# A change to a kernel

A Trainium2 kernel in raw Bass for eight cores. Each change is traced through the code before it is run; then its result is given, and at the end why.

## The inputs

From the reference program:

~~~python
kernel_name = 'mk_conv_preact_d1_conv_nchw128_79d41f'
_drawn_inputs = setup_inputs
def setup_inputs(seed: int = 0):
    np.random.seed(seed)
    _w = jnp.asarray
    def _rec_inputs():
        import jax
        import jax.numpy as jnp
        _gk = jax.random.key(seed)
        x = -8.268e-05 + 0.9999 * jax.random.normal(jax.random.fold_in(_gk, 1), (8, 128, 224, 224), jnp.float32)
        return x
    x = _rec_inputs()
    def _L0_conv_setup():
        import jax, jax.numpy as jnp
        import numpy as np
        WS = 7
        NUM_HEADS = 4
        key = jax.random.key(seed)
        k1, k2, k3 = jax.random.split(key, 3)
        B, C, H, W = (8, 128, 224, 224)
        x = jax.random.normal(k1, (B, C, H, W), dtype=jnp.float32)
        w_qkv = jax.random.normal(k2, (3 * C, C), dtype=jnp.float32) * C ** (-0.5)
        w_proj = jax.random.normal(k3, (C, C), dtype=jnp.float32) * C ** (-0.5)
        return {'x': x, 'w_qkv': w_qkv, 'w_proj': w_proj}
    _L0_conv_all = _L0_conv_setup()
    _L0_conv_in = {k: v for k, v in _L0_conv_all.items() if k in ('w_qkv', 'w_proj', )}
    del _L0_conv_all
    return {
        "x": x,
        "L0_conv_w_qkv": _L0_conv_in["w_qkv"],
        "L0_conv_w_proj": _L0_conv_in["w_proj"],
    }
def setup_inputs(seed=0):
    import zlib
    import numpy as np
    out = dict(_drawn_inputs(seed))
    spreads = {}
    factors = {}
    for name, (base, spread) in spreads.items():
        noise = np.random.default_rng([zlib.crc32(name.encode()), seed]).standard_normal(out[name].shape)
        drawn = base * np.exp(spread * noise) if base else spread * noise
        out[name] = jnp.asarray(drawn.astype(out[name].dtype))
    for name, factor in factors.items():
        out[name] = (out[name] * factor).astype(out[name].dtype)
    return out
~~~

## The kernel

This version passes the check below.

~~~python
import concourse.bass as bass
from concourse import mybir
from contextlib import ExitStack
FP32 = mybir.dt.float32
FP32R = mybir.dt.float32r
ALU = mybir.AluOpType
ACT = mybir.ActivationFunctionType
AX = mybir.AxisListType
WS = 7
N = WS * WS
NH = 4
GROUPS = 32
EPS = 1e-5
def window_attention_groupnorm_kernel(nc, x, w_qkv_t, w_proj_t, group_mean, out):
    P, PIXELS = x.shape
    C = P
    HD = C // NH
    SCALE = HD ** -0.5
    OCT = 8
    TOK = OCT * N
    UNIT = 2 * OCT
    UTOK = UNIT * N
    NUNIT = PIXELS // UTOK
    PAIRS = UNIT // 2
    PN = PAIRS * N
    HALF = P // 2
    UPS = 2
    STRIP = UPS * UTOK
    STRIPS = PIXELS // STRIP
    SLOTS = STRIPS // 2
    PIECES = STRIP // TOK
    COUNTS = PIXELS // TOK
    SLACK = HALF - N + 1
    BANK = 512
    ATTS, VALS = 4, 5
    assert NUNIT * UTOK == PIXELS and STRIPS * STRIP == PIXELS and STRIPS == 2 * SLOTS
    WARM_COUNT, WARM_COEF = 14, 12
    DEV, SPREAD, GROUP_STEPS = 1, 2, 4
    COEF_STEPS = 2
    ctx = ExitStack()
    with ctx:
        def sb(name, shape, dtype=FP32):
            return ctx.enter_context(nc.sbuf_tensor(name, shape, dtype))
        def pb(name, shape):
            return ctx.enter_context(nc.psum_tensor(name, shape, FP32))
        def sem(name):
            return ctx.enter_context(nc.semaphore(name))
        w_qkv = sb("w_qkv", [P, 3 * C])
        w_proj = sb("w_proj", [P, C])
        w_high = sb("w_high", [P, 2, C], FP32R)
        w_low = sb("w_low", [P, 2, C], FP32R)
        group = sb("group", [P, P])
        bn = sb("bn", [P, COUNTS, 6])
        mv = sb("mv", [P, 2])
        minus_mean = sb("minus_mean", [P, 1])
        dev = sb("dev", [P, 1])
        spread = sb("spread", [P, 1])
        gvar = sb("gvar", [P, 1])
        minus_half = sb("minus_half", [P, 1])
        coef = sb("coef", [P, 2])
        pixels = sb("pixels", [P, SLOTS, STRIP])
        xn = sb("xn", [P, 2, UNIT, HALF])
        xn_high = sb("xn_high", [P, 2, UTOK], FP32R)
        xn_low = sb("xn_low", [P, 2, UTOK], FP32R)
        keys = sb("keys", [P, 2, UTOK + SLACK])
        queries = sb("queries", [P, 2, UTOK])
        values = sb("values", [P, VALS, PAIRS, C])
        att = sb("att", [P, ATTS, NH, PN])
        smax = sb("smax", [P, PN])
        half = sb("half", [P, 2, PN])
        den = sb("den", [P, 2, PN])
        rden = sb("rden", [P, 2, PN])
        att_out = sb("att_out", [P, 2, PAIRS, 2, N])
        ps_s = pb("ps_scores", [P, NH, BANK])
        ps_o = pb("ps_out", [P, 2, BANK])
        ps_even = pb("ps_even", [P, BANK])
        ps_odd = pb("ps_odd", [P, BANK])
        GCOL = BANK - 1
        s_w = sem("weights_loaded")
        s_pad = sem("pads_set")
        s_x = [sem(f"strip_loaded{i}") for i in range(SLOTS)]
        s_piece = [sem(f"last_counted_octet_loaded{i}") for i in range(PIECES)]
        s_st = [sem(f"strip_stored{i}") for i in range(SLOTS)]
        s_bn = sem("strip_counted")
        s_mv = sem("channel_stats_ready")
        s_gm = sem("group_mean_in_psum")
        s_c = sem("group_steps_done")
        s_gv = sem("group_var_in_psum")
        s_cp = sem("coef_steps_done")
        s_wh = sem("weights_high_ready")
        s_wl = sem("weights_low_ready")
        s_xn = sem("unit_normalised")
        s_xh = sem("unit_high_ready")
        s_xl = sem("unit_low_ready")
        s_q_ps = sem("octet_q_in_psum")
        s_k_ps = sem("octet_k_in_psum")
        s_v_ps = sem("octet_v_in_psum")
        s_q = sem("octet_q_copied")
        s_k = sem("octet_k_copied")
        s_v = sem("octet_v_copied")
        s_s = sem("scores_in_psum")
        s_max = sem("max_ready")
        s_sub = sem("max_subtracted")
        s_e = sem("exp_ready")
        s_half = sem("half_sums_ready")
        s_den = sem("denominator_ready")
        s_r = sem("reciprocal_ready")
        s_att = sem("attention_ready")
        s_o_ps = sem("attended_in_psum")
        s_o = sem("attended_copied")
        s_p = sem("projected")
        s_res = sem("residual_added")
        def need(eng, semaphore, value):
            if value > 0:
                eng.wait_ge(semaphore, value)
        def plain(ap):
            return ap.bitcast(FP32)
        def octet_pixels(g):
            return pixels[:, g // PIECES % SLOTS, g % PIECES * TOK:(g % PIECES + 1) * TOK]
        def unit_pixels(u):
            return pixels[:, u // UPS % SLOTS, u % UPS * UTOK:(u % UPS + 1) * UTOK]
        def by_window(ap):
            return ap.rearrange("p (w n) -> p w n", n=N)
        def unit_tokens(u):
            return xn[:, u % 2, :, 0:N]
        counted = list(range(SLOTS, STRIPS)) + list(range(SLOTS))
        def loads_before(s):
            return (2 if s < SLOTS else 3) - (s % SLOTS == counted[-1])
        def steps(stages):
            offsets = [offset for _, offset in stages]
            for t in range(-max(offsets), NUNIT - min(offsets)):
                for stage, offset in stages:
                    if 0 <= t + offset < NUNIT:
                        stage(t + offset)
        block = ctx.enter_context(nc.Block())
        @block.sync
        def _(sp):
            def load(s):
                sp.dma_start(pixels[:, s % SLOTS, :],
                             x[:, s * STRIP:(s + 1) * STRIP]).then_inc(s_x[s % SLOTS], 16)
            for n, s in enumerate(counted[:-1]):
                need(sp, s_bn, n - SLOTS + 1)
                load(s)
                if n == 1:
                    sp.dma_start(w_qkv[:, :], w_qkv_t).then_inc(s_w, 16)
                    sp.dma_start(w_proj[:, :], w_proj_t).then_inc(s_w, 16)
                    sp.dma_start(group[:, :], group_mean).then_inc(s_w, 16)
            sp.wait_ge(s_bn, SLOTS)
            for o in range(PIECES):
                g = counted[-1] * PIECES + o
                sp.dma_start(octet_pixels(g), x[:, g * TOK:(g + 1) * TOK]).then_inc(s_piece[o], 16)
            for s in range(STRIPS - 1):
                sp.wait_ge(s_res, (s + 1) * UPS)
                sp.dma_start(out[:, s * STRIP:(s + 1) * STRIP],
                             pixels[:, s % SLOTS, :]).then_inc(s_st[s % SLOTS], 16)
                if 0 < s <= SLOTS:
                    sp.wait_ge(s_st[s - 1], 16)
                    load(s - 1 + SLOTS)
            for u in range(NUNIT - UPS, NUNIT):
                sp.wait_ge(s_res, u + 1)
                sp.dma_start(out[:, u * UTOK:(u + 1) * UTOK],
                             unit_pixels(u)).then_inc(s_st[SLOTS - 1], 16)
            for slot in range(SLOTS):
                sp.wait_ge(s_st[slot], 16 * (1 + (UPS if slot == SLOTS - 1 else 1)))
        @block.gpsimd
        def _(pool):
            pool.memset(xn[:, :, :, N:], 0.0).then_inc(s_pad, 1)
            pool.memset(keys[:, :, UTOK:], 0.0).then_inc(s_pad, 1)
            pool.memset(minus_half[:, :], -0.5).then_inc(s_pad, 1)
            pool.wait_ge(s_pad, 3)
            pool.wait_ge(s_c, GROUP_STEPS)
            pool.tensor_tensor(coef[:, 0:1], gvar[:, :], minus_half[:, :], ALU.pow).then_inc(s_cp, 1)
            pool.wait_ge(s_cp, 1)
            pool.tensor_tensor(coef[:, 1:2], minus_mean[:, :], coef[:, 0:1],
                               ALU.mult).then_inc(s_cp, 1)
            def low_part(u):
                if u == 0:
                    return
                pool.wait_ge(s_xl, u)
                pool.wait_ge(s_xn, u + 1)
                pool.wait_ge(s_xh, u + 1)
                need(pool, s_k_ps, 2 * (u - 1))
                pool.tensor_tensor(by_window(xn_low[:, u % 2, :]), unit_tokens(u),
                                   by_window(plain(xn_high[:, u % 2, :])),
                                   ALU.subtract).then_inc(s_xl, 1)
            def sum_halves(u):
                a = att[:, u % ATTS, :, :]
                pool.wait_ge(s_e, u + 1)
                need(pool, s_den, u)
                pool.tensor_tensor(half[:, :, :], a[:, 0:2, :], a[:, 2:4, :],
                                   ALU.add).then_inc(s_half, 1)
            def sum_heads(u):
                pool.wait_ge(s_half, u + 1)
                need(pool, s_r, u - 1)
                pool.tensor_tensor(den[:, u % 2, :], half[:, 0, :], half[:, 1, :],
                                   ALU.add).then_inc(s_den, 1)
            def normalise_attention(u):
                a = att[:, u % ATTS, :, :]
                pool.wait_ge(s_r, u + 1)
                pool.tensor_tensor(a, a, rden[:, u % 2, :].unsqueeze(1).broadcast_to([P, NH, PN]),
                                   ALU.mult).then_inc(s_att, 1)
            steps([(sum_halves, 0), (low_part, 3), (sum_heads, 0), (normalise_attention, -1)])
        @block.scalar
        def _(act):
            act.wait_ge(s_w, 48)
            act.activation(w_high[:, :, :].rearrange("p a c -> p (a c)"), w_qkv[:, 0:2 * C],
                           ACT.Copy).then_inc(s_wh, 1)
            act.wait_ge(s_cp, COEF_STEPS)
            def loaded(u):
                s = u // UPS
                act.wait_ge(s_x[s % SLOTS], 16 * loads_before(s))
            def normalise(u):
                if u == 0:
                    return
                loaded(u)
                act.wait_ge(s_xn, u)
                need(act, s_v_ps, 2 * (u - 1))
                act.activation(unit_tokens(u), by_window(unit_pixels(u)), ACT.Identity,
                               scale=coef[:, 0:1], bias=coef[:, 1:2]).then_inc(s_xn, 1)
            def high_part(u):
                loaded(u)
                need(act, s_k_ps, 2 * (u - 1))
                act.activation(xn_high[:, u % 2, :], unit_pixels(u), ACT.Identity,
                               scale=coef[:, 0:1], bias=coef[:, 1:2]).then_inc(s_xh, 1)
            def copy_q(u, o, ps):
                act.wait_ge(s_q_ps, 2 * u + o + 1)
                need(act, s_s, u - 1)
                act.activation(queries[:, u % 2, o * TOK:(o + 1) * TOK], ps[:, 0:TOK],
                               ACT.Copy).then_inc(s_q, 1)
            def copy_k(u, o, ps):
                act.wait_ge(s_k_ps, 2 * u + o + 1)
                need(act, s_s, u - 1)
                act.activation(keys[:, u % 2, o * TOK:(o + 1) * TOK], ps[:, 0:TOK],
                               ACT.Copy).then_inc(s_k, 1)
            def copy_v(u, o, ps):
                act.wait_ge(s_v_ps, 2 * u + o + 1)
                need(act, s_o_ps, u - VALS + 1)
                act.activation(values[:, u % VALS, o * PAIRS // 2:(o + 1) * PAIRS // 2, :],
                               ps[:, :].rearrange("p (a c) -> p a c", c=C), ACT.Copy).then_inc(s_v, 1)
            def copy_first_q(u):
                copy_q(u, 0, ps_even)
            def copy_first_k(u):
                copy_k(u, 0, ps_odd)
            def copy_first_v(u):
                copy_v(u, 0, ps_even)
            def copy_second_q(u):
                copy_q(u, 1, ps_odd)
            def copy_second_k(u):
                copy_k(u, 1, ps_even)
            def copy_second_v(u):
                copy_v(u, 1, ps_odd)
            def exp(u):
                a = att[:, u % ATTS, :, :]
                act.wait_ge(s_sub, u + 1)
                act.activation(a, a, ACT.Exp, scale=-SCALE).then_inc(s_e, 1)
            def copy_attended(u):
                act.wait_ge(s_o_ps, u + 1)
                need(act, s_p, u - 1)
                act.activation(att_out[:, u % 2, :, :, :].rearrange("p a j n -> p j a n"),
                               ps_o[:, :, 0:PN].rearrange("p j (a n) -> p j a n", n=N),
                               ACT.Copy).then_inc(s_o, 1)
            steps([(normalise, 1), (copy_first_v, 0), (copy_second_q, 0), (copy_attended, -4),
                   (copy_second_k, 0), (high_part, 2), (copy_second_v, 0), (exp, -1),
                   (copy_first_q, 1), (copy_first_k, 1)])
        @block.tensor
        def _(pe):
            def keep_warm(matmuls):
                for _ in range(matmuls):
                    pe.matmul(ps_odd[:, 0:2 * C], w_high[:, 0, :],
                              w_high[:, :, :].rearrange("p a c -> p (a c)"), start=True, stop=True)
            pe.wait_ge(s_wl, 1)
            pe.wait_ge(s_bn, STRIPS - 2)
            keep_warm(WARM_COUNT)
            pe.wait_ge(s_w, 48)
            pe.wait_ge(s_mv, 1)
            pe.matmul(ps_even[:, GCOL:GCOL + 1], group[:, :], mv[:, 0:1], start=True,
                      stop=True).then_inc(s_gm, 1)
            pe.wait_ge(s_c, SPREAD)
            pe.matmul(ps_even[:, GCOL:GCOL + 1], group[:, :], spread[:, :], start=True,
                      stop=True).then_inc(s_gv, 1)
            pe.wait_ge(s_pad, 3)
            keep_warm(WARM_COEF)
            pe.wait_ge(s_c, GROUP_STEPS)
            def three_passes(ps, w, u, o):
                high = xn_high[:, u % 2, o * TOK:(o + 1) * TOK]
                low = xn_low[:, u % 2, o * TOK:(o + 1) * TOK]
                pe.matmul(ps[:, 0:TOK], w_high[:, w, :], high, start=True, stop=False)
                pe.matmul(ps[:, 0:TOK], w_high[:, w, :], low, start=False, stop=False)
                return pe.matmul(ps[:, 0:TOK], w_low[:, w, :], high, start=False, stop=True)
            def project_v(u, o, ps):
                for a in range(PAIRS // 2):
                    w = o * OCT + 2 * a
                    mm = pe.matmul(ps[:, a * C:(a + 1) * C],
                                   xn[:, u % 2, w:w + 2, :].rearrange("p j n -> p (j n)"),
                                   w_qkv[:, 2 * C:3 * C], start=True, stop=True)
                return mm
            def first_q(u):
                pe.wait_ge(s_xl, u + 1)
                need(pe, s_k, 2 * u)
                three_passes(ps_even, 0, u, 0).then_inc(s_q_ps, 1)
            def first_k(u):
                need(pe, s_v, 2 * u)
                three_passes(ps_odd, 1, u, 0).then_inc(s_k_ps, 1)
            def first_v(u):
                pe.wait_ge(s_q, 2 * u + 1)
                project_v(u, 0, ps_even).then_inc(s_v_ps, 1)
            def second_q(u):
                pe.wait_ge(s_k, 2 * u + 1)
                three_passes(ps_odd, 0, u, 1).then_inc(s_q_ps, 1)
            def second_k(u):
                pe.wait_ge(s_v, 2 * u + 1)
                three_passes(ps_even, 1, u, 1).then_inc(s_k_ps, 1)
            def second_v(u):
                pe.wait_ge(s_q, 2 * u + 2)
                project_v(u, 1, ps_odd).then_inc(s_v_ps, 1)
            def scores(u):
                pe.wait_ge(s_q, 2 * u + 2)
                pe.wait_ge(s_k, 2 * u + 2)
                need(pe, s_sub, u)
                for a in range(PAIRS):
                    for j in range(2):
                        t = (2 * a + j) * N
                        for h in range(NH):
                            rows = slice(h * HD, (h + 1) * HD)
                            mm = pe.matmul(ps_s[j * HALF:(j + 1) * HALF, h, a * N:(a + 1) * N],
                                           keys[rows, u % 2, t:t + HALF],
                                           queries[rows, u % 2, t:t + N], start=True, stop=True)
                mm.then_inc(s_s, 1)
            def attend(u):
                pe.wait_ge(s_att, u + 1)
                pe.wait_ge(s_v, 2 * u + 2)
                need(pe, s_res, u)
                for a in range(PAIRS):
                    for j in range(2):
                        rows = slice(j * HALF, j * HALF + N)
                        for h in range(NH):
                            mm = pe.matmul(ps_o[h * HD:(h + 1) * HD, j, a * N:(a + 1) * N],
                                           values[rows, u % VALS, a, h * HD:(h + 1) * HD],
                                           att[rows, u % ATTS, h, a * N:(a + 1) * N],
                                           start=True, stop=True)
                mm.then_inc(s_o_ps, 1)
            def project(u):
                pe.wait_ge(s_o, u + 1)
                tokens = att_out[:, u % 2, :, :, :].rearrange("p a j n -> p (a j n)")
                for o in range(2):
                    mm = pe.matmul(ps_o[:, o, 0:TOK], w_proj[:, :],
                                   tokens[:, o * TOK:(o + 1) * TOK], start=True, stop=True)
                mm.then_inc(s_p, 1)
            steps([(first_q, 1), (scores, 0), (first_k, 1), (first_v, 1), (second_q, 1), (attend, -3),
                   (second_k, 1), (second_v, 1), (project, -3)])
        @block.vector
        def _(dve):
            dve.wait_ge(s_wh, 1)
            dve.tensor_tensor(w_low[:, :, :].rearrange("p a c -> p (a c)"), w_qkv[:, 0:2 * C],
                              plain(w_high[:, :, :]).rearrange("p a c -> p (a c)"),
                              ALU.subtract).then_inc(s_wl, 1)
            dve.wait_ge(s_pad, 3)
            for n, s in enumerate(counted):
                if n < STRIPS - 1:
                    dve.wait_ge(s_x[s % SLOTS], 16 * (n // SLOTS + 1))
                for o in range(PIECES):
                    if n == STRIPS - 1:
                        dve.wait_ge(s_piece[o], 16)
                    ins = dve.bn_stats(bn[:, n * PIECES + o, :], octet_pixels(s * PIECES + o))
                ins.then_inc(s_bn, 1)
            dve.wait_ge(s_bn, STRIPS)
            dve.bn_aggr(mv[:, :], bn[:, :, :].rearrange("p a t -> p (a t)")).then_inc(s_mv, 1)
            dve.wait_ge(s_mv, 1)
            dve.wait_ge(s_gm, 1)
            dve.tensor_tensor(dev[:, :], mv[:, 0:1], ps_even[:, GCOL:GCOL + 1],
                              ALU.subtract).then_inc(s_c, 1)
            dve.wait_ge(s_c, DEV)
            dve.scalar_tensor_tensor(spread[:, :], dev[:, :], dev[:, :], mv[:, 1:2], ALU.mult,
                                     ALU.add).then_inc(s_c, 1)
            dve.tensor_tensor(minus_mean[:, :], dev[:, :], mv[:, 0:1], ALU.subtract).then_inc(s_c, 1)
            dve.wait_ge(s_gv, 1)
            dve.tensor_scalar(gvar[:, :], ps_even[:, GCOL:GCOL + 1], EPS, None, ALU.add).then_inc(s_c, 1)
            dve.wait_ge(s_cp, COEF_STEPS)
            dve.tensor_scalar(unit_tokens(0), by_window(unit_pixels(0)), coef[:, 0:1], coef[:, 1:2],
                              ALU.mult, ALU.add).then_inc(s_xn, 1)
            dve.wait_ge(s_xn, 1)
            dve.wait_ge(s_xh, 1)
            dve.tensor_tensor(by_window(xn_low[:, 0, :]), unit_tokens(0),
                              by_window(plain(xn_high[:, 0, :])), ALU.subtract).then_inc(s_xl, 1)
            def max_of_heads(u):
                dve.wait_ge(s_s, u + 1)
                need(dve, s_sub, u)
                dve.tensor_reduce(smax[:, :], ps_s[:, :, 0:PN].rearrange("p h n -> p n h"), AX.X,
                                  ALU.max).then_inc(s_max, 1)
            def subtract_max(u):
                dve.wait_ge(s_max, u + 1)
                need(dve, s_o_ps, u - ATTS + 1)
                dve.tensor_tensor(att[:, u % ATTS, :, :],
                                  smax[:, :].unsqueeze(1).broadcast_to([P, NH, PN]),
                                  ps_s[:, :, 0:PN], ALU.subtract).then_inc(s_sub, 1)
            def reciprocal(u):
                dve.wait_ge(s_den, u + 1)
                need(dve, s_att, u - 1)
                dve.reciprocal(rden[:, u % 2, :], den[:, u % 2, :]).then_inc(s_r, 1)
            def add_residual(u):
                dve.wait_ge(s_p, u + 1)
                px = unit_pixels(u).rearrange("p (o t) -> p o t", o=2)
                dve.tensor_tensor(px, ps_o[:, :, 0:TOK], px, ALU.add).then_inc(s_res, 1)
            steps([(reciprocal, -2), (max_of_heads, 0), (subtract_max, 0), (add_residual, -3)])
def kernel(x, L0_conv_w_qkv, L0_conv_w_proj):
    import numpy as np
    import concourse.bacc as bacc
    from concourse.bass_utils import run_bass_kernel_spmd
    x = np.asarray(x)
    B, C, H, W = x.shape
    windows = x.reshape(B, C, H // WS, WS, W // WS, WS).transpose(0, 1, 2, 4, 3, 5)
    windows = np.ascontiguousarray(windows).reshape(B, C, H * W)
    size = C // GROUPS
    shared = {
        "w_qkv_t": np.ascontiguousarray(np.asarray(L0_conv_w_qkv).T),
        "w_proj_t": np.ascontiguousarray(np.asarray(L0_conv_w_proj).T),
        "group_mean": np.kron(np.eye(GROUPS, dtype=np.float32),
                              np.full((size, size), 1.0 / size, np.float32)),
    }
    maps = [{"x": windows[b], **shared} for b in range(B)]
    nc = bacc.Bacc("TRN2", target_bir_lowering=False, num_devices=B)
    args = [nc.dram_tensor(n, a.shape, FP32, kind="ExternalInput").ap() for n, a in maps[0].items()]
    out = nc.dram_tensor("out", windows.shape[1:], FP32, kind="ExternalOutput").ap()
    window_attention_groupnorm_kernel(nc, *args, out)
    r = run_bass_kernel_spmd(nc, maps, core_ids=list(range(B)))
    y = np.stack([r.results[b]["out"] for b in range(B)])
    y = y.reshape(B, C, H // WS, W // WS, WS, WS).transpose(0, 1, 2, 4, 3, 5)
    return np.ascontiguousarray(y).reshape(B, C, H, W)
~~~

## The check

Each version is built for the chip and then run in the instruction-level simulator with its race detector on. The run must end, and the outputs must be finite and agree with the reference within bounds. A version can fail by a data race, a semaphore race, a deadlock, NaN or inf, wrong values, a read of memory that it has not written, or a refusal by the build. The simulator fills memory that was never written with NaN and refuses most reads of bytes that still belong to an earlier tile.

## Change 1, to the kernel above

~~~diff
--- before.py
+++ after.py
@@ -32,7 +32,8 @@
     COUNTS = PIXELS // TOK
     SLACK = HALF - N + 1
     BANK = 512
-    ATTS, VALS = 4, 5
+    RING = 2
+    EXPS = 4
     assert NUNIT * UTOK == PIXELS and STRIPS * STRIP == PIXELS and STRIPS == 2 * SLOTS
     WARM_COUNT, WARM_COEF = 14, 12
     DEV, SPREAD, GROUP_STEPS = 1, 2, 4
@@ -49,6 +50,7 @@
         w_proj = sb("w_proj", [P, C])
         w_high = sb("w_high", [P, 2, C], FP32R)
         w_low = sb("w_low", [P, 2, C], FP32R)
+        bias = sb("bias", [P, 2])
         group = sb("group", [P, P])
         bn = sb("bn", [P, COUNTS, 6])
         mv = sb("mv", [P, 2])
@@ -64,8 +66,9 @@
         xn_low = sb("xn_low", [P, 2, UTOK], FP32R)
         keys = sb("keys", [P, 2, UTOK + SLACK])
         queries = sb("queries", [P, 2, UTOK])
-        values = sb("values", [P, VALS, PAIRS, C])
-        att = sb("att", [P, ATTS, NH, PN])
+        values = sb("values", [P, RING, PAIRS, C])
+        expd = sb("expd", [P, EXPS, NH, PN])
+        att = sb("att", [P, RING, NH, PN])
         smax = sb("smax", [P, PN])
         half = sb("half", [P, 2, PN])
         den = sb("den", [P, 2, PN])
@@ -89,15 +92,12 @@
         s_cp = sem("coef_steps_done")
         s_wh = sem("weights_high_ready")
         s_wl = sem("weights_low_ready")
-        s_xn = sem("unit_normalised")
+        s_bias_ps = sem("bias_in_psum")
+        s_bias = sem("bias_copied")
         s_xh = sem("unit_high_ready")
-        s_xl = sem("unit_low_ready")
+        s_k_ps = sem("octet_k_in_psum")
         s_q_ps = sem("octet_q_in_psum")
-        s_k_ps = sem("octet_k_in_psum")
         s_v_ps = sem("octet_v_in_psum")
-        s_q = sem("octet_q_copied")
-        s_k = sem("octet_k_copied")
-        s_v = sem("octet_v_copied")
         s_s = sem("scores_in_psum")
         s_max = sem("max_ready")
         s_sub = sem("max_subtracted")
@@ -105,10 +105,15 @@
         s_half = sem("half_sums_ready")
         s_den = sem("denominator_ready")
         s_r = sem("reciprocal_ready")
+        s_o_ps = sem("attended_in_psum")
+        s_p = sem("projected")
+        s_low = sem("unit_low_ready")
+        s_xn = sem("unit_normalised")
+        s_even = sem("even_bank_copied")
+        s_odd = sem("odd_bank_copied")
+        s_free = sem("scores_used")
         s_att = sem("attention_ready")
-        s_o_ps = sem("attended_in_psum")
         s_o = sem("attended_copied")
-        s_p = sem("projected")
         s_res = sem("residual_added")
         def need(eng, semaphore, value):
             if value > 0:
@@ -150,14 +155,16 @@
                 g = counted[-1] * PIECES + o
                 sp.dma_start(octet_pixels(g), x[:, g * TOK:(g + 1) * TOK]).then_inc(s_piece[o], 16)
             for s in range(STRIPS - 1):
-                sp.wait_ge(s_res, (s + 1) * UPS)
+                sp.wait_ge(s_o_ps, (s + 1) * UPS + 1)
                 sp.dma_start(out[:, s * STRIP:(s + 1) * STRIP],
                              pixels[:, s % SLOTS, :]).then_inc(s_st[s % SLOTS], 16)
                 if 0 < s <= SLOTS:
                     sp.wait_ge(s_st[s - 1], 16)
                     load(s - 1 + SLOTS)
             for u in range(NUNIT - UPS, NUNIT):
-                sp.wait_ge(s_res, u + 1)
+                sp.wait_ge(s_o_ps, min(u + 2, NUNIT))
+                if u == NUNIT - 1:
+                    sp.wait_ge(s_res, 1)
                 sp.dma_start(out[:, u * UTOK:(u + 1) * UTOK],
                              unit_pixels(u)).then_inc(s_st[SLOTS - 1], 16)
             for slot in range(SLOTS):
@@ -168,23 +175,19 @@
             pool.memset(keys[:, :, UTOK:], 0.0).then_inc(s_pad, 1)
             pool.memset(minus_half[:, :], -0.5).then_inc(s_pad, 1)
             pool.wait_ge(s_pad, 3)
+            def low_part(u):
+                pool.wait_ge(s_xh, u + 1)
+                pool.tensor_tensor(xn_low[:, u % RING, :], unit_pixels(u), plain(xn_high[:, u % RING, :]),
+                                   ALU.subtract).then_inc(s_low, 1)
+            for u in range(RING):
+                low_part(u)
             pool.wait_ge(s_c, GROUP_STEPS)
             pool.tensor_tensor(coef[:, 0:1], gvar[:, :], minus_half[:, :], ALU.pow).then_inc(s_cp, 1)
             pool.wait_ge(s_cp, 1)
             pool.tensor_tensor(coef[:, 1:2], minus_mean[:, :], coef[:, 0:1],
                                ALU.mult).then_inc(s_cp, 1)
-            def low_part(u):
-                if u == 0:
-                    return
-                pool.wait_ge(s_xl, u)
-                pool.wait_ge(s_xn, u + 1)
-                pool.wait_ge(s_xh, u + 1)
-                need(pool, s_k_ps, 2 * (u - 1))
-                pool.tensor_tensor(by_window(xn_low[:, u % 2, :]), unit_tokens(u),
-                                   by_window(plain(xn_high[:, u % 2, :])),
-                                   ALU.subtract).then_inc(s_xl, 1)
             def sum_halves(u):
-                a = att[:, u % ATTS, :, :]
+                a = expd[:, u % EXPS, :, :]
                 pool.wait_ge(s_e, u + 1)
                 need(pool, s_den, u)
                 pool.tensor_tensor(half[:, :, :], a[:, 0:2, :], a[:, 2:4, :],
@@ -195,62 +198,70 @@
                 pool.tensor_tensor(den[:, u % 2, :], half[:, 0, :], half[:, 1, :],
                                    ALU.add).then_inc(s_den, 1)
             def normalise_attention(u):
-                a = att[:, u % ATTS, :, :]
                 pool.wait_ge(s_r, u + 1)
-                pool.tensor_tensor(a, a, rden[:, u % 2, :].unsqueeze(1).broadcast_to([P, NH, PN]),
+                need(pool, s_o_ps, u - RING + 1)
+                pool.tensor_tensor(att[:, u % RING, :, :], expd[:, u % EXPS, :, :],
+                                   rden[:, u % 2, :].unsqueeze(1).broadcast_to([P, NH, PN]),
                                    ALU.mult).then_inc(s_att, 1)
-            steps([(sum_halves, 0), (low_part, 3), (sum_heads, 0), (normalise_attention, -1)])
+            def next_low_part(u):
+                if u >= RING:
+                    low_part(u)
+            steps([(normalise_attention, -2), (next_low_part, 3), (sum_halves, 0), (sum_heads, 0)])
         @block.scalar
         def _(act):
-            act.wait_ge(s_w, 48)
-            act.activation(w_high[:, :, :].rearrange("p a c -> p (a c)"), w_qkv[:, 0:2 * C],
-                           ACT.Copy).then_inc(s_wh, 1)
-            act.wait_ge(s_cp, COEF_STEPS)
             def loaded(u):
                 s = u // UPS
                 act.wait_ge(s_x[s % SLOTS], 16 * loads_before(s))
+            def high_part(u):
+                loaded(u)
+                need(act, s_k_ps, 2 * (u - RING + 1))
+                act.activation(xn_high[:, u % RING, :], unit_pixels(u), ACT.Copy).then_inc(s_xh, 1)
+            for u in range(RING):
+                high_part(u)
+            act.wait_ge(s_w, 48)
+            act.wait_ge(s_cp, 1)
+            act.activation(w_high[:, :, :].rearrange("p a c -> p (a c)"), w_qkv[:, 0:2 * C],
+                           ACT.Copy, scale=coef[:, 0:1]).then_inc(s_wh, 1)
+            act.wait_ge(s_cp, COEF_STEPS)
+            act.wait_ge(s_bias, 1)
+            def next_high_part(u):
+                if u >= RING:
+                    high_part(u)
             def normalise(u):
-                if u == 0:
-                    return
                 loaded(u)
-                act.wait_ge(s_xn, u)
-                need(act, s_v_ps, 2 * (u - 1))
+                need(act, s_v_ps, 2 * (u - RING + 1))
                 act.activation(unit_tokens(u), by_window(unit_pixels(u)), ACT.Identity,
                                scale=coef[:, 0:1], bias=coef[:, 1:2]).then_inc(s_xn, 1)
-            def high_part(u):
-                loaded(u)
-                need(act, s_k_ps, 2 * (u - 1))
-                act.activation(xn_high[:, u % 2, :], unit_pixels(u), ACT.Identity,
-                               scale=coef[:, 0:1], bias=coef[:, 1:2]).then_inc(s_xh, 1)
-            def copy_q(u, o, ps):
+            def copy_q(u, o, ps, copied):
                 act.wait_ge(s_q_ps, 2 * u + o + 1)
-                need(act, s_s, u - 1)
-                act.activation(queries[:, u % 2, o * TOK:(o + 1) * TOK], ps[:, 0:TOK],
-                               ACT.Copy).then_inc(s_q, 1)
-            def copy_k(u, o, ps):
+                need(act, s_s, u - RING + 1)
+                act.activation(queries[:, u % RING, o * TOK:(o + 1) * TOK], ps[:, 0:TOK],
+                               ACT.Identity, bias=bias[:, 0:1]).then_inc(copied, 1)
+            def copy_k(u, o, ps, copied):
                 act.wait_ge(s_k_ps, 2 * u + o + 1)
-                need(act, s_s, u - 1)
-                act.activation(keys[:, u % 2, o * TOK:(o + 1) * TOK], ps[:, 0:TOK],
-                               ACT.Copy).then_inc(s_k, 1)
-            def copy_v(u, o, ps):
+                need(act, s_s, u - RING + 1)
+                act.activation(keys[:, u % RING, o * TOK:(o + 1) * TOK], ps[:, 0:TOK],
+                               ACT.Identity, bias=bias[:, 1:2]).then_inc(copied, 1)
+            def copy_v(u, o, ps, copied):
                 act.wait_ge(s_v_ps, 2 * u + o + 1)
-                need(act, s_o_ps, u - VALS + 1)
-                act.activation(values[:, u % VALS, o * PAIRS // 2:(o + 1) * PAIRS // 2, :],
-                               ps[:, :].rearrange("p (a c) -> p a c", c=C), ACT.Copy).then_inc(s_v, 1)
+                need(act, s_o_ps, u - RING + 1)
+                act.activation(values[:, u % RING, o * PAIRS // 2:(o + 1) * PAIRS // 2, :],
+                               ps[:, :].rearrange("p (a c) -> p a c", c=C),
+                               ACT.Copy).then_inc(copied, 1)
+            def copy_first_k(u):
+                copy_k(u, 0, ps_even, s_even)
             def copy_first_q(u):
-                copy_q(u, 0, ps_even)
-            def copy_first_k(u):
-                copy_k(u, 0, ps_odd)
+                copy_q(u, 0, ps_odd, s_odd)
+            def copy_second_q(u):
+                copy_q(u, 1, ps_even, s_even)
             def copy_first_v(u):
-                copy_v(u, 0, ps_even)
-            def copy_second_q(u):
-                copy_q(u, 1, ps_odd)
+                copy_v(u, 0, ps_odd, s_odd)
+            def copy_second_v(u):
+                copy_v(u, 1, ps_even, s_even)
             def copy_second_k(u):
-                copy_k(u, 1, ps_even)
-            def copy_second_v(u):
-                copy_v(u, 1, ps_odd)
+                copy_k(u, 1, ps_odd, s_odd)
             def exp(u):
-                a = att[:, u % ATTS, :, :]
+                a = expd[:, u % EXPS, :, :]
                 act.wait_ge(s_sub, u + 1)
                 act.activation(a, a, ACT.Exp, scale=-SCALE).then_inc(s_e, 1)
             def copy_attended(u):
@@ -259,16 +270,16 @@
                 act.activation(att_out[:, u % 2, :, :, :].rearrange("p a j n -> p j a n"),
                                ps_o[:, :, 0:PN].rearrange("p j (a n) -> p j a n", n=N),
                                ACT.Copy).then_inc(s_o, 1)
-            steps([(normalise, 1), (copy_first_v, 0), (copy_second_q, 0), (copy_attended, -4),
-                   (copy_second_k, 0), (high_part, 2), (copy_second_v, 0), (exp, -1),
-                   (copy_first_q, 1), (copy_first_k, 1)])
+            steps([(copy_attended, -4), (copy_second_k, 0), (copy_second_v, -3), (copy_first_k, 1),
+                   (next_high_part, 2), (copy_first_q, 1), (exp, -1), (copy_second_q, 1),
+                   (copy_first_v, -2), (normalise, -1)])
         @block.tensor
         def _(pe):
             def keep_warm(matmuls):
                 for _ in range(matmuls):
-                    pe.matmul(ps_odd[:, 0:2 * C], w_high[:, 0, :],
-                              w_high[:, :, :].rearrange("p a c -> p (a c)"), start=True, stop=True)
-            pe.wait_ge(s_wl, 1)
+                    pe.matmul(ps_odd[:, 0:2 * C], xn_high[:, 0, 0:C], xn_high[:, 0, 0:2 * C],
+                              start=True, stop=True)
+            pe.wait_ge(s_xh, 1)
             pe.wait_ge(s_bn, STRIPS - 2)
             keep_warm(WARM_COUNT)
             pe.wait_ge(s_w, 48)
@@ -280,10 +291,16 @@
                       stop=True).then_inc(s_gv, 1)
             pe.wait_ge(s_pad, 3)
             keep_warm(WARM_COEF)
-            pe.wait_ge(s_c, GROUP_STEPS)
+            pe.wait_ge(s_cp, COEF_STEPS)
+            for w in range(2):
+                mm = pe.matmul(ps_even[:, GCOL - w:GCOL - w + 1], w_qkv[:, w * C:(w + 1) * C],
+                               coef[:, 1:2], start=True, stop=True)
+            mm.then_inc(s_bias_ps, 1)
+            pe.wait_ge(s_wl, 1)
+            pe.wait_ge(s_bias, 1)
             def three_passes(ps, w, u, o):
-                high = xn_high[:, u % 2, o * TOK:(o + 1) * TOK]
-                low = xn_low[:, u % 2, o * TOK:(o + 1) * TOK]
+                high = xn_high[:, u % RING, o * TOK:(o + 1) * TOK]
+                low = xn_low[:, u % RING, o * TOK:(o + 1) * TOK]
                 pe.matmul(ps[:, 0:TOK], w_high[:, w, :], high, start=True, stop=False)
                 pe.matmul(ps[:, 0:TOK], w_high[:, w, :], low, start=False, stop=False)
                 return pe.matmul(ps[:, 0:TOK], w_low[:, w, :], high, start=False, stop=True)
@@ -294,66 +311,84 @@
                                    xn[:, u % 2, w:w + 2, :].rearrange("p j n -> p (j n)"),
                                    w_qkv[:, 2 * C:3 * C], start=True, stop=True)
                 return mm
+            def first_k(u):
+                pe.wait_ge(s_low, 1).then_inc(s_low, -1)
+                if u > 0:
+                    pe.wait_ge(s_even, 1).then_inc(s_even, -1)
+                three_passes(ps_even, 1, u, 0).then_inc(s_k_ps, 1)
             def first_q(u):
-                pe.wait_ge(s_xl, u + 1)
-                need(pe, s_k, 2 * u)
-                three_passes(ps_even, 0, u, 0).then_inc(s_q_ps, 1)
-            def first_k(u):
-                need(pe, s_v, 2 * u)
-                three_passes(ps_odd, 1, u, 0).then_inc(s_k_ps, 1)
+                if u > 0:
+                    pe.wait_ge(s_odd, 1).then_inc(s_odd, -1)
+                three_passes(ps_odd, 0, u, 0).then_inc(s_q_ps, 1)
+            def second_q(u):
+                pe.wait_ge(s_even, 1).then_inc(s_even, -1)
+                three_passes(ps_even, 0, u, 1).then_inc(s_q_ps, 1)
+            def second_k(u):
+                pe.wait_ge(s_odd, 1).then_inc(s_odd, -1)
+                three_passes(ps_odd, 1, u, 1).then_inc(s_k_ps, 1)
             def first_v(u):
-                pe.wait_ge(s_q, 2 * u + 1)
-                project_v(u, 0, ps_even).then_inc(s_v_ps, 1)
-            def second_q(u):
-                pe.wait_ge(s_k, 2 * u + 1)
-                three_passes(ps_odd, 0, u, 1).then_inc(s_q_ps, 1)
-            def second_k(u):
-                pe.wait_ge(s_v, 2 * u + 1)
-                three_passes(ps_even, 1, u, 1).then_inc(s_k_ps, 1)
+                pe.wait_ge(s_xn, 1).then_inc(s_xn, -1)
+                if u != NUNIT - 3:
+                    pe.wait_ge(s_odd, 1).then_inc(s_odd, -1)
+                project_v(u, 0, ps_odd).then_inc(s_v_ps, 1)
             def second_v(u):
-                pe.wait_ge(s_q, 2 * u + 2)
-                project_v(u, 1, ps_odd).then_inc(s_v_ps, 1)
+                if u < NUNIT - 3:
+                    pe.wait_ge(s_even, 1).then_inc(s_even, -1)
+                project_v(u, 1, ps_even).then_inc(s_v_ps, 1)
             def scores(u):
-                pe.wait_ge(s_q, 2 * u + 2)
-                pe.wait_ge(s_k, 2 * u + 2)
-                need(pe, s_sub, u)
+                if u == NUNIT - 1:
+                    pe.wait_ge(s_odd, 1).then_inc(s_odd, -1)
+                if u > 0:
+                    pe.wait_ge(s_free, 1).then_inc(s_free, -1)
                 for a in range(PAIRS):
                     for j in range(2):
                         t = (2 * a + j) * N
                         for h in range(NH):
                             rows = slice(h * HD, (h + 1) * HD)
                             mm = pe.matmul(ps_s[j * HALF:(j + 1) * HALF, h, a * N:(a + 1) * N],
-                                           keys[rows, u % 2, t:t + HALF],
-                                           queries[rows, u % 2, t:t + N], start=True, stop=True)
+                                           keys[rows, u % RING, t:t + HALF],
+                                           queries[rows, u % RING, t:t + N], start=True, stop=True)
                 mm.then_inc(s_s, 1)
             def attend(u):
-                pe.wait_ge(s_att, u + 1)
-                pe.wait_ge(s_v, 2 * u + 2)
-                need(pe, s_res, u)
+                if u >= NUNIT - 4:
+                    pe.wait_ge(s_even, 1).then_inc(s_even, -1)
+                if u == NUNIT - 1:
+                    pe.wait_ge(s_odd, 1).then_inc(s_odd, -1)
+                pe.wait_ge(s_att, 1).then_inc(s_att, -1)
+                if u > 0:
+                    pe.wait_ge(s_res, 1).then_inc(s_res, -1)
                 for a in range(PAIRS):
                     for j in range(2):
                         rows = slice(j * HALF, j * HALF + N)
                         for h in range(NH):
                             mm = pe.matmul(ps_o[h * HD:(h + 1) * HD, j, a * N:(a + 1) * N],
-                                           values[rows, u % VALS, a, h * HD:(h + 1) * HD],
-                                           att[rows, u % ATTS, h, a * N:(a + 1) * N],
+                                           values[rows, u % RING, a, h * HD:(h + 1) * HD],
+                                           att[rows, u % RING, h, a * N:(a + 1) * N],
                                            start=True, stop=True)
                 mm.then_inc(s_o_ps, 1)
             def project(u):
-                pe.wait_ge(s_o, u + 1)
-                tokens = att_out[:, u % 2, :, :, :].rearrange("p a j n -> p (a j n)")
+                pe.wait_ge(s_o, 1).then_inc(s_o, -1)
+                tokens = att_out[:, u % RING, :, :, :].rearrange("p a j n -> p (a j n)")
                 for o in range(2):
                     mm = pe.matmul(ps_o[:, o, 0:TOK], w_proj[:, :],
                                    tokens[:, o * TOK:(o + 1) * TOK], start=True, stop=True)
                 mm.then_inc(s_p, 1)
-            steps([(first_q, 1), (scores, 0), (first_k, 1), (first_v, 1), (second_q, 1), (attend, -3),
-                   (second_k, 1), (second_v, 1), (project, -3)])
+            def step(t):
+                for stage, offset in ((attend, -4), (second_v, -3), (second_k, 0), (project, -4),
+                                      (first_k, 1), (first_q, 1), (scores, 0), (second_q, 1),
+                                      (first_v, -2)):
+                    if 0 <= t + offset < NUNIT:
+                        stage(t + offset)
+            TURNS = (NUNIT - 1 - 4) // 2
+            for t in range(-1, 4):
+                step(t)
+            with pe.Fori(0, TURNS):
+                step(4)
+                step(5)
+            for t in range(4 + 2 * TURNS, NUNIT + 4):
+                step(t)
         @block.vector
         def _(dve):
-            dve.wait_ge(s_wh, 1)
-            dve.tensor_tensor(w_low[:, :, :].rearrange("p a c -> p (a c)"), w_qkv[:, 0:2 * C],
-                              plain(w_high[:, :, :]).rearrange("p a c -> p (a c)"),
-                              ALU.subtract).then_inc(s_wl, 1)
             dve.wait_ge(s_pad, 3)
             for n, s in enumerate(counted):
                 if n < STRIPS - 1:
@@ -375,13 +410,14 @@
             dve.tensor_tensor(minus_mean[:, :], dev[:, :], mv[:, 0:1], ALU.subtract).then_inc(s_c, 1)
             dve.wait_ge(s_gv, 1)
             dve.tensor_scalar(gvar[:, :], ps_even[:, GCOL:GCOL + 1], EPS, None, ALU.add).then_inc(s_c, 1)
-            dve.wait_ge(s_cp, COEF_STEPS)
-            dve.tensor_scalar(unit_tokens(0), by_window(unit_pixels(0)), coef[:, 0:1], coef[:, 1:2],
-                              ALU.mult, ALU.add).then_inc(s_xn, 1)
-            dve.wait_ge(s_xn, 1)
-            dve.wait_ge(s_xh, 1)
-            dve.tensor_tensor(by_window(xn_low[:, 0, :]), unit_tokens(0),
-                              by_window(plain(xn_high[:, 0, :])), ALU.subtract).then_inc(s_xl, 1)
+            dve.wait_ge(s_wh, 1)
+            dve.scalar_tensor_tensor(w_low[:, :, :].rearrange("p a c -> p (a c)"), w_qkv[:, 0:2 * C],
+                                     coef[:, 0:1], plain(w_high[:, :, :]).rearrange("p a c -> p (a c)"),
+                                     ALU.mult, ALU.subtract).then_inc(s_wl, 1)
+            dve.wait_ge(s_bias_ps, 1)
+            dve.tensor_scalar(bias[:, 0:1], ps_even[:, GCOL:GCOL + 1], 1.0, None, ALU.mult)
+            dve.tensor_scalar(bias[:, 1:2], ps_even[:, GCOL - 1:GCOL], 1.0, None,
+                              ALU.mult).then_inc(s_bias, 1)
             def max_of_heads(u):
                 dve.wait_ge(s_s, u + 1)
                 need(dve, s_sub, u)
@@ -389,13 +425,14 @@
                                   ALU.max).then_inc(s_max, 1)
             def subtract_max(u):
                 dve.wait_ge(s_max, u + 1)
-                need(dve, s_o_ps, u - ATTS + 1)
-                dve.tensor_tensor(att[:, u % ATTS, :, :],
+                need(dve, s_den, u - EXPS + 3)
+                dve.tensor_tensor(expd[:, u % EXPS, :, :],
                                   smax[:, :].unsqueeze(1).broadcast_to([P, NH, PN]),
                                   ps_s[:, :, 0:PN], ALU.subtract).then_inc(s_sub, 1)
+                if u < NUNIT - 1:
+                    dve.wait_ge(s_sub, u + 1).then_inc(s_free, 1)
             def reciprocal(u):
                 dve.wait_ge(s_den, u + 1)
-                need(dve, s_att, u - 1)
                 dve.reciprocal(rden[:, u % 2, :], den[:, u % 2, :]).then_inc(s_r, 1)
             def add_residual(u):
                 dve.wait_ge(s_p, u + 1)
~~~

### Trace

1. The diff, hunk by hunk.
   - Constants: `ATTS, VALS` become `RING = 2`, `EXPS = 4`.
   - Buffers: `bias` and `expd` (4 slots) are added; `values` and `att` drop to 2 slots.
   - Semaphores: `s_even`, `s_odd`, `s_free`, `s_low`, `s_bias_ps` and `s_bias` are new; `s_q`, `s_k`, `s_v` and `s_xl` go.
   - SP: the stores wait on `s_o_ps` instead of `s_res`; only the last unit waits `s_res` at 1.
   - Pool: `low_part` works on raw pixels; `normalise_attention` goes from `expd` to `att`, with a new stage order.
   - ACT: `high_part` is a raw copy, `w_high` is scaled by `coef`, bias is added in the q/k copies, and the order is new.
   - PE: warm-up on `xn_high`, two bias matmuls, counted-down waits, and a `Fori` loop over `step(4)`, `step(5)`.
   - DVE: a scaled `w_low`, two bias copies, `expd`, an `s_free` increment; `reciprocal` loses its `s_att` wait.

2. Sizes. PIXELS = 224*224 = 50176, UTOK = 784, so NUNIT = 64, STRIPS = 32, SLOTS = 16, PN = 392. In fp32 `values` falls by 3*8*128*4 = 12288 bytes, `att` falls by 2*4*392*4 = 12544, and `expd` adds 4*4*392*4 = 25088. The two falls total 24832, so with 8 bytes for `bias` the net growth is 264 bytes. Growth is small.

3. Start-up. Does PE read `xn_high` before it is written? `keep_warm` follows `pe.wait_ge(s_xh, 1)`, and `high_part(0)` writes all of slot 0. `w_high` waits `s_w` 48 and `s_cp` 1, so the weights and `coef[:, 0:1]` exist. The bias matmuls write columns 511 and 510 of `ps_even` after `s_cp` 2, which follows the DVE read of `gvar`'s source through `s_c`. DVE reads them after `s_bias_ps`, and PE and ACT wait `s_bias`. The two DVE copies write different columns, and the second carries the increment; the Trainium skill's PSUM page calls the VectorE queue strict FIFO. Start-up holds.

4. Is the algebra preserved? With xn = a*x + b per channel, Wq*xn = (Wq*a)*x + Wq*b. `w_high` plus `w_low` is the scaled weight, and `bias` is `w_qkv` against `coef[:, 1:2]`. The v path still reads `xn`. The values agree.

5. Bank turns on PE for t = -1, 0, 1. first_k(0) and first_q(0) skip their waits; second_q(0) takes `s_even` from copy_first_k(0); second_k(0) takes `s_odd` from copy_first_q(0); first_k(1) takes `s_even` from copy_second_q(0). At t = 2 first_v(0) takes `s_odd` left by copy_first_q(3). At t = 3 second_v(0) takes `s_even` from copy_second_q(3), and second_k(3) takes `s_odd` from copy_first_v(0). The turns alternate correctly.

6. Does scores(u) see its operands? second_k(u) at t = u is followed by first_q(u+1), whose `s_odd` wait covers that copy, and scores(u) comes afterwards. In the same step first_k(u+1) waits out an even-bank copy issued on ACT after second_q(u)'s, so the queries are there. At t = 63 there is no first_q, and `if u == NUNIT - 1` supplies the odd wait.

7. Is `expd` reused too early? subtract_max(4) needs `s_den` at 3, that is, sum_heads(2). Pool's step 2 runs normalise_attention(0) before sum_heads(2), and the skill describes each Q7 core as FIFO, with completion needing all eight, so the read of slot 0 has ended. The same order covers `rden`: reciprocal(u) waits sum_heads(u), which stands after normalise_attention(u-2). `xn_low` slot reuse passes through `s_xh`, which passed `s_k_ps` 2*(u-1). All three close.

8. The loop. `for t in range(-1, 4)` peels steps -1 to 3; TURNS = (64-1-4)//2 = 29; the body is `step(4)` and `step(5)`, covering t = 4 to 61; the tail runs 62 to 67. A Python `if` in a body is decided once, when it is built. Which guards see special values there? first_k(5), first_q(5), scores(4), first_v(2) and second_v(1) are all ordinary. attend at `step(4)` is attend(0).

9. `attend` contains `if u > 0:` before `pe.wait_ge(s_res, 1).then_inc(s_res, -1)`. In the body built from `step(4)`, u = 0, so no `s_res` wait is emitted. In `step(5)`, u = 1 and it is emitted. The first trip is correct: unit 0 has nothing to wait for. On the second trip the same instructions serve unit 2, and they do not wait for add_residual(1). Every even unit from 2 to 56 runs so; the loop's last trip covers t = 60 and 61, units 56 and 57, and the tail waits again.

10. Does anything else order attend(2) after add_residual(1)? add_residual(1) waits `s_p` at 2 and reads `ps_o[:, :, 0:TOK]`, both banks. DVE's step 4 runs reciprocal(2), max_of_heads(4), subtract_max(4), add_residual(1).
   - `s_att` for unit 2 comes from normalise_attention(2), which waits reciprocal(2), ahead of add_residual(1) on DVE.
   - scores(5), PE's last DVE-dependent wait, takes `s_free` of subtract_max(4), also ahead of it.
   - first_v(3)'s `s_xn` and `s_odd` come from ACT, and copy_attended there needs only `s_o_ps` and `s_p`.

   No chain exists. After project(1) PE can reach attend(2) and write columns of both `ps_o` banks while DVE reads the projected unit 1 from them.

11. SP repeats the gap. Strip 0 is stored after `sp.wait_ge(s_o_ps, (s + 1) * UPS + 1)` = 3, which is attend(2) complete. That was meant to imply add_residual(1), which writes the same pixels in place. With the wait absent, the DMA may read `pixels` slot 0 while DVE still writes unit 1. For strip s the awaited attend is 2s+2, always even, so every store up to the loop's end is affected.

12. `s_res` itself then drifts. Unit 0's increment is consumed by attend(1), but unit 1's is left over, so attend(3) can pass on it before add_residual(2). Each later trip leaves one more, and SP's final `sp.wait_ge(s_res, 1)` can pass early. This comes after the first unordered pair. The surplus blocks nothing, so no hang follows from it.

13. Weighing. Slot rings, bank turns, bias and the algebra hold. The missing `s_res` wait in the rolled body leaves PE's write of `ps_o` in unit 2 unordered with DVE's read for unit 1, on every schedule, whichever comes first in time. The SP store and the drifting count follow it. The forecast is a data race, with a semaphore race on `s_res` as the nearest alternative.

Verdict before the run: it fails with a data race (chance of passing: 5 in 100).

### Result

The version failed with a data race.

~~~text
PsumBankConflict: PSUM bank conflict (core 0): PE WRITE(ps_out) and the earlier DVE READ(ps_out) both use PSUM bank 4, partitions 0-31, and nothing orders them: the earlier instruction is DVE instruction #151 and engine PE is only synchronized with DVE instructions through #150.
Prior Instruction I-4339 : DVE TensorTensor wait:S[projected]>=2 out=[dt.float32@pixels_set+784:[[25088, 128], [1, 784]]] in=[dt.float32@ps_out_set:[[1024, 128], [512, 2], [1, 392]], dt.float32@pixels_set+784:[[25088, 128], [1, 784]]] op=AluOpType.add  update:S[residual_added]++1
Current Instruction I-3177 :  PE Matmult out=[dt.float32@ps_out_set:[[1024, 32], [1, 49]]] in=[dt.float32@att_set:[[3136, 49], [1, 49]], dt.float32@values_set:[[2048, 49], [1, 32]]] start_tensor_calc=True stop_tensor_calc=True tile_size=(64, 32) tile_position=(0, 0) 
~~~

## Trying a fix

Steps 9 and 10 found it. DVE #151, at `projected` >= 2 and `pixels_set+784`, is add_residual(1); PE, synchronized only through #150, writes `ps_out` in the rolled attend(2). The body must be built from attend(1) and attend(2), so both emit the `s_res` wait.

~~~diff
--- before.py
+++ after.py
@@ -380,11 +380,11 @@
                     if 0 <= t + offset < NUNIT:
                         stage(t + offset)
-            TURNS = (NUNIT - 1 - 4) // 2
-            for t in range(-1, 4):
+            TURNS = (NUNIT - 1 - 5) // 2
+            for t in range(-1, 5):
                 step(t)
             with pe.Fori(0, TURNS):
-                step(4)
                 step(5)
-            for t in range(4 + 2 * TURNS, NUNIT + 4):
+                step(6)
+            for t in range(5 + 2 * TURNS, NUNIT + 4):
                 step(t)
         @block.vector
~~~

Step 4 is peeled, so attend(0) alone skips `s_res`. TURNS stays 29 and the body covers t = 5 to 62, before the special guards of t = 63. Both bodies keep their slot parity. The 63 attend waits leave one of 64 increments for SP, and the store waits regain their meaning. Bank counts and the tail recount correctly. The remaining risk is a second fault, in slot reuse or in a counted-down semaphore, that the first one hid. Chance of passing: 85 in 100.

The patched version passed the check.

The pass confirms that rolling from step 5 closes the fault in the simulator; the patched version was not run on a chip. The patch cures it and gives up nothing of the change: 29 turns stay, and one unrolled step moves from the tail to the head. One claim is too strong, "must be built from attend(1) and attend(2)": `step(6)` and `step(7)` would also emit both waits. No other place needs mending.

## Why change 1 failed

A Python guard is settled when the program is built, so the waits of a rolled body are those of the units it is built from, on every trip. Before the change `need(pe, s_res, u)` was evaluated for each unrolled unit, and every `attend` after the first waited for the residual.

The Trainium skill's PSUM page says a TensorE write and a VectorE read of one bank and quadrant at once raise a collision and corrupt data. On a chip the results could be wrong wherever the two overlap; that was not run.

The trace in hindsight. The forecast before the change was right. Steps 9 and 10 decided it. Step 6 is false for units 0 to 2: "an even-bank copy issued on ACT after second_q(u)'s". There `second_v` does not yet run, so `first_k(u+1)` takes the count of `copy_second_q(u)` itself; the operands are still covered. It is false for unit 63 too: there is no `first_k(64)`, and `second_v(60)`, earlier in that step, takes the count of `copy_second_q(63)` before `scores(63)`. The second faults of steps 11 and 12, the early store and the drifting `s_res`, are absent from the patched version, where each `attend` after unit 0 consumes one count. Its pass supports steps 3, 5 and 7 in the simulator only.

To carry over. When unrolled steps become a `Fori` body, evaluate each Python guard at the units the body is built from, and check that every wait needed on later trips is emitted there.
